# A change to a kernel

A Trainium2 kernel in raw Bass. Each change is traced through the code before it is run; then its result is given, and at the end why.

## The inputs

From the reference program:

~~~python
kernel_name = 'mk_adj_preln_d1_adj_256_335a5b'
_drawn_inputs = setup_inputs
def setup_inputs(seed: int = 0):
    np.random.seed(seed)
    _w = jnp.asarray
    def _rec_inputs():
        import jax
        import jax.numpy as jnp
        _gk = jax.random.key(seed)
        x = -0.000929 + 1 * jax.random.normal(jax.random.fold_in(_gk, 1), (8192, 256), jnp.float32)
        _a = jax.random.bernoulli(jax.random.fold_in(_gk, 2), 0.00390625, (8192, 8192))
        _a = jnp.logical_or(_a, jnp.eye(8192, dtype=bool))
        _af = _a.astype(jnp.float32)
        _af = _af * jax.random.uniform(jax.random.fold_in(_gk, 3), (8192, 8192), jnp.float32, 0.05, 1)
        adj = _af
        return x, adj
    x, adj = _rec_inputs()
    def _L0_gnn_setup():
        import jax, jax.numpy as jnp
        import numpy as np
        N = 4096
        IN = 256
        H = 8
        D = 32
        ALPHA = 0.2
        key = jax.random.key(seed)
        ks = jax.random.split(key, 9)
        xav = lambda k, sh: jax.random.normal(k, sh, jnp.float32) * np.float32(np.sqrt(2.0 / (sh[0] + sh[-1])))
        return {'x': jax.random.normal(ks[0], (N, IN), jnp.float32), 'adj_matrix': jax.random.uniform(ks[1], (N, N), jnp.float32), 'W': xav(ks[2], (H * D, IN)), 'We': xav(ks[3], (H, 1)), 'be': jnp.zeros((H,), jnp.float32), 'a_src': xav(ks[4], (H, D)), 'a_dst': xav(ks[5], (H, D)), 'Wr': xav(ks[6], (H * D, IN)), 'br': jnp.zeros((H * D,), jnp.float32)}
    _L0_gnn_all = _L0_gnn_setup()
    _L0_gnn_in = {k: v for k, v in _L0_gnn_all.items() if k in ('W', 'We', 'be', 'a_src', 'a_dst', 'Wr', 'br', )}
    del _L0_gnn_all
    return {
        "x": x,
        "adj": adj,
        "L0_gnn_W": _L0_gnn_in["W"],
        "L0_gnn_We": _L0_gnn_in["We"],
        "L0_gnn_be": _L0_gnn_in["be"],
        "L0_gnn_a_src": _L0_gnn_in["a_src"],
        "L0_gnn_a_dst": _L0_gnn_in["a_dst"],
        "L0_gnn_Wr": _L0_gnn_in["Wr"],
        "L0_gnn_br": _L0_gnn_in["br"],
    }
def setup_inputs(seed=0):
    import zlib
    import numpy as np
    out = dict(_drawn_inputs(seed))
    spreads = {'L0_gnn_be': (0.0, 0.8), 'L0_gnn_br': (0.0, 0.1)}
    factors = {'L0_gnn_We': 3.947, 'L0_gnn_a_src': 2.776}
    for name, (base, spread) in spreads.items():
        noise = np.random.default_rng([zlib.crc32(name.encode()), seed]).standard_normal(out[name].shape)
        drawn = base * np.exp(spread * noise) if base else spread * noise
        out[name] = jnp.asarray(drawn.astype(out[name].dtype))
    for name, factor in factors.items():
        out[name] = (out[name] * factor).astype(out[name].dtype)
    return out
~~~

## The kernel

This version passes the check below. Parts that the changes do not touch are left out, as marked.

~~~python
import concourse.bass as bass
from concourse import mybir
from contextlib import ExitStack
F32 = mybir.dt.float32
BF16 = mybir.dt.bfloat16
U32 = mybir.dt.uint32
I32 = mybir.dt.int32
ALU = mybir.AluOpType
ACT = mybir.ActivationFunctionType
AX = mybir.AxisListType
P = 128
ALPHA = 0.2
EPS = 1e-5
SEG = 256
SLOTS = 64
SHORT = 48
FIRM = 40
# ... lines 18 to 23 stand in the diff
CHUNK = 64
MAIN, SLOW = 0, 1
def build(nc, x, adj, W, We, be, a_src, a_dst, Wr, br, out):
    N, IN = x.shape
    H, D = a_src.shape
    E = D + 1
    C = H * E
    RS = IN + H
    T = N // P
    NSEG = N // SEG
# ... lines 34 to 40 stand in the diff
    r_rows = nc.dram_tensor("r_rows", (N, IN), F32, kind="Internal").ap()
    ctx = ExitStack()
    with ctx:
        def sb(name, shape, dt=F32):
            return ctx.enter_context(nc.sbuf_tensor(name, shape, dt))
        def ps(name, shape):
            return ctx.enter_context(nc.psum_tensor(name, shape, F32))
# ... lines 48 to 84 stand in the diff
        own = sb("own", [P, SLOTS])
        pen = sb("pen", [P, 2, SLOTS])
        vhi = sb("vhi", [P, SLOTS], U32)
# ... lines 88 to 97 stand in the diff
        plan = sb("plan", [1, 2, 3], U32)
# ... lines 99 to 110 stand in the diff
        v_in = sb("v_in", [P, CHUNK])
        p_tr = [ps(f"p_tr{i}", [P, IN]) for i in range(2)]
        p_a = [ps(f"p_a{i}", [P, C]) for i in range(2)]
        p_b = [ps(f"p_b{i}", [P, RS]) for i in range(2)]
        p_st = ps("p_st", [P, 2 * P])
# ... lines 116 to 121 stand in the diff
        diag_ok = sem("diag_ok")
        wtr_ok = sem("wtr_ok")
        wtr_used = sem("wtr_used")
# ... lines 125 to 135 left out
        base_ok = sem("base_ok")
        adj_in = [sem(f"adj_in{i}") for i in range(2)]
        segs_done = sem("segs_done")
        count_ok = sem("count_ok")
        kept_ok = sem("kept_ok")
        worst_tr = sem("worst_tr")
        plan_self = sem("plan_self")
        list_ok = sem("list_ok")
        rows_in = [sem(f"rows_in{g}") for g in range(NG)]
        z_ok = sem("z_ok")
        p_ok = sem("p_ok")
        w_ok = sem("w_ok")
        sum_ok = sem("sum_ok")
        done = sem("done")
        v_ok = sem("v_ok")
        score0_ok = sem("score0_ok")
        r_ld = [sem(f"r_ld{i}") for i in range(2)]
        o_ok = sem("o_ok")
        o_st = [sem(f"o_st{i}") for i in range(2)]
        todo_ok = sem("todo_ok")
        sl_h = sem("sl_h")
        sl_v = sem("sl_v")
        sl_r = sem("sl_r")
        sl_z = sem("sl_z")
        sl_p = sem("sl_p")
        sl_w = sem("sl_w")
        sl_sum = sem("sl_sum")
        sl_free = sem("sl_free")
        sl_o = sem("sl_o")
        sl_st = sem("sl_st")
        passed = {k: sem(f"passed_{k}") for k in ("sp", "pool", "act", "dve", "pe")}
        def wait_reg(eng, name, sm, value):
            eng.wait_ge(sm, value)
            eng.sem_inc(passed[name], 1)
        block = ctx.enter_context(nc.Block())
        @block.sync
        def _(sp):
            for n, (dst, src) in enumerate(((w_nat, W), (wr_nat, Wr))):
                sp.dma_start(dst[:, :, :], src.rearrange("(c p) i -> p c i", p=P)).then_inc(w_in, 16)
            with nc.allow_non_contiguous_dma(reason="small vectors"):
# ... lines 176 to 179 left out
                sp.dma_start(we_row[:, :], We.rearrange("h o -> o h").partition_broadcast(P)).then_inc(w_in, 16)
            sp.dma_start(bias_row[0:1, IN:RS], be.rearrange("(o h) -> o h", o=1)).then_inc(w_in, 16)
            sp.dma_start(bias_row[0:1, 0:IN], br.rearrange("(o h) -> o h", o=1)).then_inc(w_in, 16)
            xt = x.rearrange("(t p) c -> p t c", p=P)
            for q in range(XQ):
                a, b = q * T // XQ, (q + 1) * T // XQ
                sp.dma_start(x_sb[:, a:b, :], xt[:, a:b, :]).then_inc(x_in[q], 16)
            for t in range(2):
                sp.dma_start(adj_t[:, t, :], adj[t * P:(t + 1) * P, :]).then_inc(adj_in[t], 16)
            with sp.Fori(0, T // 2) as i:
                for b in range(2):
                    wait_reg(sp, "sp", hrow_ok, 2 * i + b + 3)
                    sp.dma_start(h_rows[bass.ds((2 * i + b) * P, P), :], h_row[:, b, :]).then_inc(h_st[b], 16)
                    wait_reg(sp, "sp", rrow_ok, 2 * i + b + 3)
                    sp.dma_start(r_rows[bass.ds((2 * i + b) * P, P), :], r_row[:, b, :]).then_inc(r_st[b], 16)
            for b in range(2):
                sp.wait_ge(r_st[b], 16 * (T // 2) + 16)
            def load_r(t, b, n):
                wait_reg(sp, "sp", o_ok, t + 1)
                sp.dma_start(r_in[:, b, :], r_rows[bass.ds(t * P, P), :]).then_inc(r_ld[b], 16)
            def load_adj(t, b):
                wait_reg(sp, "sp", segs_done, t + 1)
                wait_reg(sp, "sp", count_ok, t + 1)
                sp.dma_start(adj_t[:, b, :], adj[bass.ds((t + 2) * P, P), :]).then_inc(adj_in[b], 16)
            def store_o(t, b):
                wait_reg(sp, "sp", o_ok, t + 3)
                sp.dma_start(out[bass.ds(t * P, P), :], o_buf[:, b, :]).then_inc(o_st[b], 16)
            load_r(0, 0, 0)
            load_adj(0, 0)
            with sp.Fori(0, T // 2 - 2) as i:
# ... lines 210 to 217 left out
                    load_adj(t, t % 2)
                store_o(t - 1, (t - 1) % 2)
            store_o(T - 1, (T - 1) % 2)
# ... lines 221 to 244 stand in the diff
                                    base=0, pattern=[[-1, P]], channel_multiplier=1).then_inc(consts, 1)
            nc.gpsimd.iota(seg_i[:, :, :], [[SEG, NSEG], [0, 8]], base=CODE, channel_multiplier=0).then_inc(base_ok, 1)
            nc.gpsimd.iota(row_i[:, :], [[0, 1]], base=0, channel_multiplier=1).then_inc(base_ok, 1)
            for b in range(2):
# ... lines 249 to 255 stand in the diff
                wait_reg(pool, "pool", list_ok, t + 1)
                longest = pool.value_load(plan[0:1, b, 0:1], min_val=0, max_val=SLOTS)
                for s in range(SLOTS):
                    if s < FIRM:
                        if s % GS == 0:
                            wait_reg(pool, "pool", sum_ok, NG * t + s // GS + 1)
                        gather(b, s)
# ... lines 263 to 269 stand in the diff
                    gather_tile(2 * i + b, b)
        @block.scalar
        def _(act):
            act.wait_ge(var_ok, 1)
            nc.scalar.activation(rstd[:, :], mom[:, 1, :], ACT.Sqrt).then_inc(std_ok, 1)
            act.wait_ge(norm_ok, 1)
            def norm(t, b):
                wait_reg(act, "act", tr_ok, t + 1)
# ... lines 278 to 303 stand in the diff
                wait_reg(act, "act", v_ok, t + 1)
                s0 = score0[:, b, :].rearrange("p (s h) -> p s h", h=H)
                for h in range(H):
# ... lines 307 to 335 stand in the diff
            pe.wait_ge(w_in, 16 * (5 + 2 * KC))
            n = 0
            for nat in (w_nat, wr_nat):
                for c in range(KC):
                    for k in range(KC):
                        if n >= 2:
                            pe.wait_ge(wtr_used, n - 1)
                        nc.tensor.transpose(p_tr[n % 2][:, 0:P], nat[:, c, k * P:(k + 1) * P],
                                            ident[:, :]).then_inc(wtr_ok, 1)
                        n += 1
            pe.wait_ge(diag_ok, 1)
            for k in range(KC):
                for c in range(KC):
                    last = nc.tensor.matmul(p_b[k][:, 0:2 * H], w_nat[:, c, k * P:(k + 1) * P], a_diag[:, c, :],
                                            start=(c == 0), stop=(c == KC - 1))
                last.then_inc(wtr_ok, 1)
            pe.wait_ge(wtr_used, n + KC)
            def tr(t, b):
                wait_reg(pe, "pe", hn_ok, t + 1)
                wait_reg(pe, "pe", ht_ok, t + 1)
                for k in range(KC):
                    last = nc.tensor.transpose(p_tr[b][:, k * P:(k + 1) * P], hn[:, b, k * P:(k + 1) * P], ident[:, :])
                last.then_inc(tr_ok, 1)
            tr(0, 0)
            def project(t, b):
# ... lines 361 to 369 left out
                last = nc.tensor.matmul(p_b[b][:, :], ones[0:1, :], bias_row[0:1, :], start=False, stop=True)
                last.then_inc(mm_ok, 1)
            with pe.Fori(0, T // 2 - 1) as i:
# ... lines 373 to 378 left out
            def turn(t):
                wait_reg(pe, "pe", kept_ok, t + 3)
                nc.tensor.transpose(p_st[0:1, 0:P], kept[:, 0:1], ident[:, :])
                nc.tensor.transpose(p_st[0:1, P:2 * P], kept[:, 1:2], ident[:, :]).then_inc(worst_tr, 1)
# ... lines 383 to 389 stand in the diff
                wait_reg(pe, "pe", list_ok, t + 1)
                longest = pe.value_load(plan[0:1, b, 0:1], min_val=0, max_val=SLOTS)
                wait_reg(pe, "pe", done, t + 1)
                for g in range(NS - 1):
                    part(t, b, g, False, 1)
                with pe.If(longest > SHORT):
                    part(t, b, NS - 1, False, 1)
                    for g in range(NS, NG):
                        part(t, b, g, g == NG - 1, 1)
                with pe.Else():
                    part(t, b, NS - 1, True, 1 + NG - NS)
            turn(0)
            with pe.Fori(0, T // 2 - 1) as i:
                for b in range(2):
                    turn(2 * i + b + 1)
                    sums(2 * i + b, b)
            turn(T - 1)
# ... lines 407 to 430 stand in the diff
            V.memset(cum[:, :], 0.0)
            V.memset(z[:, :], 0.0)
            V.memset(ords[:, :], 0.0)
            v.wait_ge(w_in, 16 * (5 + 2 * KC))
            v.drain()
            for n in range(2):
                for c in range(KC):
                    for q in range(HC):
                        r = slice(q * D, (q + 1) * D)
                        last = V.tensor_copy(a_diag[r, c, n * H + c * HC + q:n * H + c * HC + q + 1],
                                             a_col[r, n, c:c + 1])
            last.then_inc(diag_ok, 1)
            heads = w_t[:, :, 0:C].rearrange("p k (h e) -> p k h e", e=E)
            n = 0
            for is_r in range(2):
                for c in range(KC):
                    for k in range(KC):
                        v.wait_ge(wtr_ok, n + 1)
                        if is_r:
                            V.tensor_copy(wr_t[:, k, c * P:(c + 1) * P], p_tr[n % 2][:, 0:P]).then_inc(wtr_used, 1)
                        else:
                            V.tensor_copy(heads[:, k, c * HC:(c + 1) * HC, 0:D],
                                          p_tr[n % 2][:, 0:P].rearrange("p (h d) -> p h d", d=D)).then_inc(wtr_used, 1)
                        n += 1
            for k in range(KC):
                v.wait_ge(wtr_ok, n + k + 1)
                V.tensor_copy(wr_t[:, k, IN:RS], p_b[k][:, 0:H])
                V.tensor_copy(heads[:, k, :, D], p_b[k][:, H:2 * H]).then_inc(wtr_used, 1)
            for q in range(XQ):
                v.wait_ge(x_in[q], 16)
                with v.Fori(q * T // XQ, (q + 1) * T // XQ) as t:
                    V.bn_stats(stats[:, t, :], x_sb[:, t, :])
            v.drain()
            V.tensor_tensor(mom[:, 0, :], stats[:, :, 1], stats[:, :, 4], ALU.add)
            V.tensor_tensor(mom[:, 1, :], stats[:, :, 2], stats[:, :, 5], ALU.add)
            V.tensor_tensor(mom[:, 2, :], stats[:, :, 1], stats[:, :, 4], ALU.subtract)
            v.drain()
            V.tensor_tensor(mom[:, 2, :], mom[:, 2, :], mom[:, 2, :], ALU.mult)
            V.tensor_scalar(mom[:, 0, :], mom[:, 0, :], 0.5, None, ALU.mult)
            V.tensor_scalar(mom[:, 1, :], mom[:, 1, :], 1.0 / IN, EPS, ALU.mult, ALU.add)
            v.drain()
            V.scalar_tensor_tensor(mom[:, 1, :], mom[:, 2, :], 0.25, mom[:, 1, :], ALU.mult, ALU.add).then_inc(var_ok, 1)
            v.wait_ge(std_ok, 1)
# ... lines 474 to 479 stand in the diff
                V.tensor_copy(h_t[:, b, :], p_tr[b][:, :]).then_inc(ht_ok, 1)
            def residual(t, b, i):
                wait_reg(v, "dve", mm_ok, t + 3)
                wait_reg(v, "dve", r_st[b], 16 * i + 16)
                V.tensor_copy(s_src[:, bass.ds(t, 1), :].squeeze(1), p_b[b][:, IN:RS])
                V.tensor_tensor(r_row[:, b, :], p_b[b][:, 0:IN], x_sb[:, bass.ds(t, 1), :].squeeze(1),
                                ALU.add).then_inc(rrow_ok, 1)
            copy_ht(0, 0)
            with v.Fori(0, T // 2 - 1) as i:
                for b in range(2):
                    copy_ht(2 * i + b + 1, 1 - b)
                    residual(2 * i + b, b, i)
# ... lines 492 to 500 stand in the diff
                wait_reg(v, "dve", adj_in[b], loads)
                for n in range(NSEG):
                    V.max(top_v[:, 8 * n:8 * n + 8], adj_t[:, b, n * SEG:(n + 1) * SEG])
                v.drain()
                for n in range(NSEG):
                    last = V.max_index(top_j[:, 8 * n:8 * n + 8], top_v[:, 8 * n:8 * n + 8],
# ... lines 507 to 517 stand in the diff
                V.tensor_scalar(key_hi[:, :], code[:, :], 16, None, ALU.logical_shift_left)
                V.tensor_tensor(kept[:, 1:2], kept[:, 1:2], kept[:, 0:1], ALU.not_equal)
                v.drain()
                V.scalar_tensor_tensor(kept[:, 1:2], kept[:, 0:1], float(SLOTS), kept[:, 1:2],
                                       ALU.is_gt, ALU.max).then_inc(kept_ok, 1)
                bits = vpos[:, :].bitcast(U32)
                V.scalar_tensor_tensor(key_lo[:, :], bits, 0xFFFF, key_hi[:, :], ALU.bitwise_and, ALU.bitwise_or)
                v.drain()
                V.scalar_tensor_tensor(key_hi[:, :], bits, 16, key_hi[:, :], ALU.logical_shift_right, ALU.bitwise_or)
# ... lines 527 to 539 left out
                V.tensor_reduce(worst[:, :], p_st[0:1, :].rearrange("p (a q) -> p a q", q=P), axis=AX.X, op=ALU.max)
                v.drain()
                V.tensor_copy(flags[0:1, bass.ds(t, 1)], worst[:, 1:2])
                V.tensor_scalar(cut[:, 0:1], worst[:, 0:1], float(SLOTS), None, ALU.min)
                v.drain()
                for n, g in enumerate((NS - 1, NS)):
                    V.tensor_scalar(cut[:, n + 1:n + 2], cut[:, 0:1], float(-GS * g), FIRM % GS if n == 0 else 0.0,
                                    ALU.add, ALU.max)
                v.drain()
                V.tensor_scalar(cut[:, 1:], cut[:, 1:], float(GS), 16.0, ALU.min, ALU.mult)
                v.drain()
                V.tensor_tensor(cum[:, 1:], cum[:, 1:], cut[:, 1:], ALU.add)
                V.tensor_copy(cum[:, 0:1], cut[:, 0:1])
                v.drain()
                V.tensor_copy(plan[:, b, :], cum[:, :]).then_inc(plan_self, 1)
                rank(4, SHORT // 8)
                wait_reg(v, "dve", plan_self, t + 1)
                longest = v.value_load(plan[0:1, b, 0:1], min_val=0, max_val=SLOTS)
                with v.If(longest > SHORT):
                    rank(SHORT // 8, SLOTS // 8)
                with v.Else():
                    V.memset(list_hi[:, SHORT:], 0)
                    V.memset(list_lo[:, SHORT:], 0)
# ... lines 563 to 565 left out
                V.tensor_scalar(own[:, :], f(list_hi[:, :]), 0.0, row_id[:, 0:1], ALU.is_equal, ALU.mult)
                V.tensor_scalar(pen[:, b, :], f(list_hi[:, :]), 0.0, PAD, ALU.is_equal, ALU.mult)
                v.drain()
                V.scalar_tensor_tensor(vlist[:, b, :], list_lo[:, :], 0xFFFF, vhi[:, :],
                                       ALU.bitwise_and, ALU.bitwise_or).then_inc(v_ok, 1)
                V.tensor_tensor(idx[:, b, :], nb[:, :], own[:, :], ALU.add).then_inc(list_ok, 1)
                V.tensor_scalar(row_id[:, :], row_id[:, :], float(P), None, ALU.add)
# ... lines 573 to 579 stand in the diff
                V.scalar_tensor_tensor(zz, zz, ALPHA, zz, ALU.mult, ALU.max)
                v.drain()
                V.tensor_reduce(gmax[:, :], zz.rearrange("p (s h) -> p h s", h=H), axis=AX.X, op=ALU.max)
                v.drain()
# ... lines 584 to 591 stand in the diff
                longest, upto_a, upto_b = [v.value_load(plan[0:1, b, n:n + 1], min_val=lo, max_val=hi) for n, lo, hi in
                                           ((0, 0, SLOTS), (1, 16, 16 * GS * T), (2, 0, 16 * GS * T))]
                wait_reg(v, "dve", score0_ok, t + 1)
                for g in range(NS - 1):
                    wait_reg(v, "dve", rows_in[g], (t + 1) * 16 * GS)
                wait_reg(v, "dve", rows_in[NS - 1], upto_a)
                with v.If(longest > SHORT):
                    wait_reg(v, "dve", rows_in[NS], upto_b)
                    score(t, b, SLOTS)
                with v.Else():
                    score(t, b, SHORT)
                if prev is not None:
# ... lines 604 to 617 stand in the diff
            def finish(b, sums, stored, freed):
                a3 = sums.rearrange("p (h e) -> p h e", e=E)
                V.reciprocal(rden[:, :], a3[:, :, D])
                v.drain()
                prod = V.tensor_tensor(o_buf[:, b, :].rearrange("p (h d) -> p h d", d=D), a3[:, :, 0:D],
                                       bc(rden[:, :], [P, H, D], 2), ALU.mult)
                if freed is not None:
                    prod.then_inc(freed, 1)
                v.drain()
                V.tensor_tensor(o_buf[:, b, :], o_buf[:, b, :], r_in[:, b, :], ALU.add).then_inc(stored, 1)
            v.drain()
            pack(0, 0, 16)
            pack(1, 1, 16)
            attend(0, 0, None)
            with v.Fori(0, T // 2 - 1) as i:
                pack(2 * i + 2, 0, 16 * i + 32)
                attend(2 * i + 1, 1, (2 * i, 0, i))
                pack(2 * i + 3, 1, 16 * i + 32)
                attend(2 * i + 2, 0, (2 * i + 1, 1, i))
            attend(T - 1, 1, (T - 2, 0, T // 2 - 1))
            settle(T - 1, 1, T // 2 - 1)
            v.drain()
# ... lines 640 to 691 stand in the diff
    import concourse.bacc as _bacc
    from concourse import mybir as _mybir
# ... lines 694 to 696 left out
    for name in _INS:
        a = _np.ascontiguousarray(inputs[name])
        arrays[f"in_{name}_dram"] = a
        args.append(nc.dram_tensor(f"in_{name}_dram", a.shape, _mybir.dt.from_np(a.dtype), kind="ExternalInput").ap())
    args.append(nc.dram_tensor("out_0_dram", inputs["x"].shape, _mybir.dt.float32, kind="ExternalOutput").ap())
# ... lines 702 to 704 left out
~~~

## The check

Each version is built for the chip and then run in the instruction-level simulator with its race detector on. The run must end, and the outputs must be finite and agree with the reference within bounds. A version can fail by a data race, a semaphore race, a deadlock, NaN or inf, wrong values, a read of memory that it has not written, or a refusal by the build. The simulator fills memory that was never written with NaN and refuses most reads of bytes that still belong to an earlier tile.

## Change 1, to the kernel above

~~~diff
--- before.py
+++ after.py
@@ -18,6 +18,7 @@
 GS = 16
 NG = SLOTS // GS
 NS = SHORT // GS
+ROWS = 2 * SHORT + SLOTS - SHORT
 CODE = 8192
 PAD = -3.0e38
 FLOOR = -5.0e37
@@ -34,7 +35,7 @@
     KC = IN // P
     HC = H // KC
     XQ = 4
-    CNT = 2048
+    CNT = 1024
     NCNT = N // CNT
     NCH = N // CHUNK
     h_rows = nc.dram_tensor("h_rows", (N, C), F32, kind="Internal").ap()
@@ -48,37 +49,39 @@
         def sem(name):
             return ctx.enter_context(nc.semaphore(name))
         ident = sb("ident", [P, P])
-        ones = sb("ones", [1, P])
-        w_nat = sb("w_nat", [P, KC, IN])
-        wr_nat = sb("wr_nat", [P, KC, IN])
-        w_t = sb("w_t", [P, KC, C])
-        wr_t = sb("wr_t", [P, KC, RS])
         a_col = sb("a_col", [P, 2, KC])
         a_diag = sb("a_diag", [P, KC, 2 * H])
-        bias_row = sb("bias_row", [1, RS])
         we_row = sb("we_row", [P, H])
-        stats = sb("stats", [P, T, 6])
-        mom = sb("mom", [P, 3, T])
-        rstd = sb("rstd", [P, T])
-        nmr = sb("nmr", [P, T])
-        hn = sb("hn", [P, 2, IN])
-        h_t = sb("h_t", [P, 2, IN])
-        h_row = sb("h_row", [P, 2, C])
-        r_row = sb("r_row", [P, 2, IN])
         s_src = sb("s_src", [P, T, H])
-        gath = sb("gath", [P, SLOTS * C])
+        gath = sb("gath", [P, ROWS * C])
+        used = [T * IN]
+        def before(*shape):
+            n = 1
+            for k in shape:
+                n *= k
+            used[0] += n
+            flat = gath[:, used[0] - n:used[0]]
+            return flat.rearrange("p (a b) -> p a b", a=shape[0]) if len(shape) == 2 else flat
+        w_nat, wr_nat = before(KC, IN), before(KC, IN)
+        w_t, wr_t = before(KC, C), before(KC, RS)
+        stats = before(T, 6)
+        hn, h_t, r_row = before(2, IN), before(2, IN), before(2, IN)
+        h_row = before(2, C)
+        mom, rstd, nmr = before(3, T), before(T), before(T)
+        seg_i = before(NSEG, 8).bitcast(I32)
+        ones, bias_row = before(P)[0:1, :], before(RS)[0:1, :]
         adj_t = sb("adj_t", [P, 2, N])
-        seg_i = sb("seg_i", [P, NSEG, 8], I32)
         seg_base = sb("seg_base", [P, NSEG * 8])
         row_i = sb("row_i", [P, 1], I32)
         row_id = sb("row_id", [P, 1])
         top_v = sb("top_v", [P, NSEG * 8])
         top_j = sb("top_j", [P, NSEG * 8], U32)
-        col = sb("col", [P, NSEG * 8])
         vpos = sb("vpos", [P, NSEG * 8])
         code = sb("code", [P, NSEG * 8], U32)
         key_hi = sb("key_hi", [P, NSEG * 8], U32)
         key_lo = sb("key_lo", [P, NSEG * 8], U32)
+        col = key_lo[:, :].bitcast(F32)
+        junk = key_hi[:, :].bitcast(F32)
         list_hi = sb("list_hi", [P, SLOTS], U32)
         list_lo = sb("list_lo", [P, SLOTS], U32)
         nb = sb("nb", [P, SLOTS], U32)
@@ -88,10 +91,9 @@
         vlist = sb("vlist", [P, 2, SLOTS], U32)
         idx = sb("idx", [P, 2, SLOTS], U32)
         score0 = sb("score0", [P, 2, SLOTS * H])
-        sgn = sb("sgn", [P, 2, CNT], BF16)
+        sgn = sb("sgn", [P, CNT], BF16)
         npos = sb("npos", [P, 2, NCNT])
         kept = sb("kept", [P, 2])
-        junk = sb("junk", [P, NSEG * 8])
         worst = sb("worst", [1, 2])
         cut = sb("cut", [1, 3])
         cum = sb("cum", [1, 3])
@@ -99,12 +101,13 @@
         flags = sb("flags", [1, T])
         ords = sb("ords", [1, T + 1])
         todo = sb("todo", [1, T, 2], U32)
+        total = sb("total", [1, 1], U32)
         z = sb("z", [P, SLOTS * H])
         dmax = sb("dmax", [P, H])
         corr = sb("corr", [P, H])
         gmax = sb("gmax", [P, H])
         m = sb("m", [P, 2, H])
-        acc = sb("acc", [P, C])
+        acc = z[:, 0:C]
         rden = sb("rden", [P, H])
         r_in = sb("r_in", [P, 2, IN])
         o_buf = sb("o_buf", [P, 2, IN])
@@ -116,6 +119,8 @@
         x_sb = gath[:, 0:T * IN].rearrange("p (t c) -> p t c", c=IN)
         slots = gath[:, :].rearrange("p (s c) -> p s c", c=C)
         cells = gath[:, :].rearrange("p (a e) -> p a e", e=E)
+        def row(b, s):
+            return b * SHORT + s if s < SHORT else SHORT + s
         w_in = sem("w_in")
         x_in = [sem(f"x_in{q}") for q in range(XQ)]
         consts = sem("consts")
@@ -221,24 +226,26 @@
             for b in range(2):
                 sp.wait_ge(o_st[b], 16 * (T // 2) + 16)
             sp.wait_ge(todo_ok, 1)
-            with sp.Fori(0, T) as t:
-                flag = sp.value_load(todo[0:1, t, 0:1], min_val=0, max_val=1)
-                nth = sp.value_load(todo[0:1, t, 1:2], min_val=0, max_val=T)
-                with sp.If(flag > 0):
-                    wait_reg(sp, "sp", sl_free, nth * NCH + 1)
-                    sp.dma_start(r_in[:, 0, :], r_rows[bass.ds(t * P, P), :]).then_inc(sl_r, 16)
-                    with sp.Fori(0, NCH) as i:
-                        wait_reg(sp, "sp", sl_free, nth * NCH + i + 1)
-                        sp.dma_start(slots[:, 0:CHUNK, :],
-                                     h_rows[bass.ds(i * CHUNK, CHUNK), :].partition_broadcast(P)).then_inc(sl_h, 16)
-                        sp.dma_start(v_in[:, :], adj[bass.ds(t * P, P), bass.ds(i * CHUNK, CHUNK)]).then_inc(sl_v, 16)
-                    wait_reg(sp, "sp", sl_o, nth + 1)
-                    sp.dma_start(out[bass.ds(t * P, P), :], o_buf[:, 0, :]).then_inc(sl_st, 16)
-                    wait_reg(sp, "sp", sl_st, 16 * nth + 32)
+            flagged = sp.value_load(total[0:1, 0:1], min_val=0, max_val=T)
+            with sp.If(flagged > 0):
+                with sp.Fori(0, T) as t:
+                    flag = sp.value_load(todo[0:1, t, 0:1], min_val=0, max_val=1)
+                    nth = sp.value_load(todo[0:1, t, 1:2], min_val=0, max_val=T)
+                    with sp.If(flag > 0):
+                        wait_reg(sp, "sp", sl_free, nth * NCH + 1)
+                        sp.dma_start(r_in[:, 0, :], r_rows[bass.ds(t * P, P), :]).then_inc(sl_r, 16)
+                        with sp.Fori(0, NCH) as i:
+                            wait_reg(sp, "sp", sl_free, nth * NCH + i + 1)
+                            sp.dma_start(slots[:, 0:CHUNK, :],
+                                         h_rows[bass.ds(i * CHUNK, CHUNK), :].partition_broadcast(P)).then_inc(sl_h, 16)
+                            sp.dma_start(v_in[:, :], adj[bass.ds(t * P, P), bass.ds(i * CHUNK, CHUNK)]).then_inc(sl_v, 16)
+                        wait_reg(sp, "sp", sl_o, nth + 1)
+                        sp.dma_start(out[bass.ds(t * P, P), :], o_buf[:, 0, :]).then_inc(sl_st, 16)
+                        wait_reg(sp, "sp", sl_st, 16 * nth + 32)
         @block.gpsimd
         def _(pool):
             nc.gpsimd.memset(ident[:, :], 0.0).then_inc(base_ok, 1)
-            nc.gpsimd.memset(gath[:, T * IN:SLOTS * C], 0.0).then_inc(consts, 1)
+            nc.gpsimd.memset(gath[:, used[0]:ROWS * C], 0.0).then_inc(consts, 1)
             nc.gpsimd.memset(ones[:, :], 1.0).then_inc(consts, 1)
             pool.wait_ge(base_ok, 1)
             nc.gpsimd.affine_select(out=ident[:, :], in_=ident[:, :], compare_op=ALU.not_equal, fill=1.0,
@@ -249,7 +256,7 @@
                 pool.wait_ge(h_st[b], 16 * (T // 2) + 16)
                 pool.wait_ge(r_st[b], 16 * (T // 2) + 16)
             def gather(b, s):
-                pool.indirect_dma_start(slots[:, s, :], None, h_rows[:, :],
+                pool.indirect_dma_start(slots[:, row(b, s), :], None, h_rows[:, :],
                                         bass.IndirectOffsetOnAxis(ap=idx[:, b, s:s + 1], axis=0)
                                         ).then_inc(rows_in[s // GS], 16)
             def gather_tile(t, b):
@@ -263,7 +270,7 @@
                     else:
                         with pool.If(longest > s):
                             if s % GS == 0:
-                                wait_reg(pool, "pool", sum_ok, NG * t + s // GS + 1)
+                                wait_reg(pool, "pool", sum_ok, NG * t + 2 * NG)
                             gather(b, s)
             with pool.Fori(0, T // 2) as i:
                 for b in range(2):
@@ -278,26 +285,25 @@
                 nc.scalar.activation(hn[:, b, :], x_sb[:, t, :], ACT.Relu, scale=rstd[:, bass.ds(t, 1)],
                                      bias=nmr[:, bass.ds(t, 1)]).then_inc(hn_ok, 1)
             norm(0, 0)
+            norm(1, 1)
             def evacuate(t, b, i):
                 wait_reg(act, "act", mm_ok, t + 3)
                 wait_reg(act, "act", h_st[b], 16 * i + 16)
                 nc.scalar.activation(h_row[:, b, :], p_a[b][:, 0:C], ACT.Copy).then_inc(hrow_ok, 1)
             with act.Fori(0, T // 2 - 1) as i:
                 for b in range(2):
-                    norm(2 * i + b + 1, 1 - b)
+                    norm(2 * i + b + 2, b)
                     evacuate(2 * i + b, b, i)
-            norm(T - 1, 1)
             evacuate(T - 2, 0, T // 2 - 1)
             evacuate(T - 1, 1, T // 2 - 1)
             def count(t, b, loads):
                 wait_reg(act, "act", adj_in[b], loads)
                 wait_reg(act, "act", kept_ok, t + 1)
                 for q in range(NCNT):
-                    if q >= 2:
-                        act.drain()
-                    nc.scalar.activation(sgn[:, q % 2, :], adj_t[:, b, q * CNT:(q + 1) * CNT], ACT.Relu)
                     act.drain()
-                    last = nc.scalar.activation(sgn[:, q % 2, :], sgn[:, q % 2, :], ACT.Sign,
+                    nc.scalar.activation(sgn[:, :], adj_t[:, b, q * CNT:(q + 1) * CNT], ACT.Relu)
+                    act.drain()
+                    last = nc.scalar.activation(sgn[:, :], sgn[:, :], ACT.Sign,
                                                 accum_out=npos[:, b, q:q + 1])
                 last.then_inc(count_ok, 1)
             def score_edges(t, b):
@@ -307,29 +313,33 @@
                     last = nc.scalar.activation(s0[:, :, h], vlist[:, b, :].bitcast(F32), ACT.Identity,
                                                 scale=we_row[:, h:h + 1], bias=s_src[:, t, h:h + 1])
                 last.then_inc(score0_ok, 1)
-            def exps(t):
+            def exps(t, b):
                 wait_reg(act, "act", z_ok, t + 1)
-                nc.scalar.activation(cells[:, :, D], z[:, :], ACT.Exp).then_inc(p_ok, 1)
+                wait_reg(act, "act", sum_ok, NG * t + 2 * NG)
+                nc.scalar.activation(cells[:, b * SHORT * H:(b + 1) * SHORT * H, D], z[:, 0:SHORT * H], ACT.Exp)
+                nc.scalar.activation(cells[:, 2 * SHORT * H:, D], z[:, SHORT * H:], ACT.Exp).then_inc(p_ok, 1)
             count(0, 0, 16)
             score_edges(0, 0)
             with act.Fori(0, T // 2 - 1) as i:
                 for b in range(2):
                     count(2 * i + b + 1, 1 - b, 16 * (i + b) + 16)
                     score_edges(2 * i + b + 1, 1 - b)
-                    exps(2 * i + b)
+                    exps(2 * i + b, b)
             count(T - 1, 1, 16 * (T // 2))
             score_edges(T - 1, 1)
-            exps(T - 2)
-            exps(T - 1)
+            exps(T - 2, 0)
+            exps(T - 1, 1)
             act.wait_ge(todo_ok, 1)
-            with act.Fori(0, T) as t:
-                flag = act.value_load(todo[0:1, t, 0:1], min_val=0, max_val=1)
-                nth = act.value_load(todo[0:1, t, 1:2], min_val=0, max_val=T)
-                with act.If(flag > 0):
-                    with act.Fori(0, NCH) as i:
-                        wait_reg(act, "act", sl_z, nth * NCH + i + 1)
-                        nc.scalar.activation(cells[:, 0:CHUNK * H, D], score0[:, 0, :], ACT.Exp)
-                        nc.scalar.activation(corr[:, :], dmax[:, :], ACT.Exp).then_inc(sl_p, 1)
+            flagged = act.value_load(total[0:1, 0:1], min_val=0, max_val=T)
+            with act.If(flagged > 0):
+                with act.Fori(0, T) as t:
+                    flag = act.value_load(todo[0:1, t, 0:1], min_val=0, max_val=1)
+                    nth = act.value_load(todo[0:1, t, 1:2], min_val=0, max_val=T)
+                    with act.If(flag > 0):
+                        with act.Fori(0, NCH) as i:
+                            wait_reg(act, "act", sl_z, nth * NCH + i + 1)
+                            nc.scalar.activation(cells[:, 0:CHUNK * H, D], score0[:, 0, :], ACT.Exp)
+                            nc.scalar.activation(corr[:, :], dmax[:, :], ACT.Exp).then_inc(sl_p, 1)
         @block.tensor
         def _(pe):
             pe.wait_ge(consts, 3)
@@ -383,7 +393,7 @@
             def part(t, b, g, stop, n):
                 wait_reg(pe, "pe", w_ok, NG * t + g + 1)
                 for s in range(g * GS, g * GS + GS):
-                    last = nc.tensor.matmul(p_a[b][:, :], ident[:, :], slots[:, s, :],
+                    last = nc.tensor.matmul(p_a[b][:, :], ident[:, :], slots[:, row(b, s), :],
                                             start=(s == 0), stop=(stop and s == g * GS + GS - 1))
                 last.then_inc(sum_ok, n)
             def sums(t, b):
@@ -407,24 +417,26 @@
             sums(T - 2, 0)
             sums(T - 1, 1)
             pe.wait_ge(todo_ok, 1)
-            with pe.Fori(0, T) as t:
-                flag = pe.value_load(todo[0:1, t, 0:1], min_val=0, max_val=1)
-                nth = pe.value_load(todo[0:1, t, 1:2], min_val=0, max_val=T)
-                with pe.If(flag > 0):
-                    with pe.Fori(0, NCH) as i:
-                        wait_reg(pe, "pe", sl_p, nth * NCH + i + 1)
-                        wait_reg(pe, "pe", sl_w, nth * NCH + i + 1)
-                        for s in range(CHUNK):
-                            last = nc.tensor.matmul(p_a[0][:, 0:C], ident[:, :], slots[:, s, :],
-                                                    start=(s == 0), stop=(s == CHUNK - 1))
-                        last.then_inc(sl_sum, 1)
+            flagged = pe.value_load(total[0:1, 0:1], min_val=0, max_val=T)
+            with pe.If(flagged > 0):
+                with pe.Fori(0, T) as t:
+                    flag = pe.value_load(todo[0:1, t, 0:1], min_val=0, max_val=1)
+                    nth = pe.value_load(todo[0:1, t, 1:2], min_val=0, max_val=T)
+                    with pe.If(flag > 0):
+                        with pe.Fori(0, NCH) as i:
+                            wait_reg(pe, "pe", sl_p, nth * NCH + i + 1)
+                            wait_reg(pe, "pe", sl_w, nth * NCH + i + 1)
+                            for s in range(CHUNK):
+                                last = nc.tensor.matmul(p_a[0][:, 0:C], ident[:, :], slots[:, s, :],
+                                                        start=(s == 0), stop=(s == CHUNK - 1))
+                            last.then_inc(sl_sum, 1)
         @block.vector
         def _(v):
             V = nc.vector
             def bc(ap, shape, axis):
                 return ap.unsqueeze(axis).broadcast_to(shape)
             for sm, n in ((tr_ok, 2), (ht_ok, 2), (mm_ok, 2), (hrow_ok, 2), (rrow_ok, 2), (kept_ok, 2),
-                          (done, 2), (o_ok, 2), (sum_ok, NG), (sl_free, 1), (sl_st, 16),
+                          (done, 2), (o_ok, 2), (sum_ok, 2 * NG), (sl_free, 1), (sl_st, 16),
                           *((st, 16) for st in (*h_st, *r_st, *o_st))):
                 v.sem_inc(sm, n)
             V.memset(a_diag[:, :, :], 0.0)
@@ -474,6 +486,9 @@
             V.reciprocal(rstd[:, :], rstd[:, :])
             v.drain()
             V.scalar_tensor_tensor(nmr[:, :], mom[:, 0, :], -1.0, rstd[:, :], ALU.mult, ALU.mult).then_inc(norm_ok, 1)
+            v.wait_ge(base_ok, 3)
+            V.tensor_copy(seg_base[:, :], seg_i[:, :, :].rearrange("p n k -> p (n k)"))
+            V.tensor_copy(row_id[:, :], row_i[:, :])
             def copy_ht(t, b):
                 wait_reg(v, "dve", tr_ok, t + 3)
                 wait_reg(v, "dve", mm_ok, t + 1)
@@ -492,9 +507,6 @@
             copy_ht(T - 1, 1)
             residual(T - 2, 0, T // 2 - 1)
             residual(T - 1, 1, T // 2 - 1)
-            v.wait_ge(base_ok, 3)
-            V.tensor_copy(seg_base[:, :], seg_i[:, :, :].rearrange("p n k -> p (n k)"))
-            V.tensor_copy(row_id[:, :], row_i[:, :])
             def f(ap):
                 return ap.bitcast(F32)
             def pack(t, b, loads):
@@ -507,11 +519,11 @@
                                        adj_t[:, b, n * SEG:(n + 1) * SEG])
                 last.then_inc(segs_done, 1)
                 v.drain()
-                V.tensor_tensor(col[:, :], top_j[:, :], seg_base[:, :], ALU.add)
+                V.tensor_tensor(col, top_j[:, :], seg_base[:, :], ALU.add)
                 V.tensor_scalar(vpos[:, :], top_v[:, :], 0.0, None, ALU.max)
-                V.tensor_scalar(junk[:, :], top_v[:, :], 0.0, 0.0, ALU.is_gt, ALU.add, accum_out=kept[:, 0:1])
-                v.drain()
-                V.scalar_tensor_tensor(code[:, :], vpos[:, :], 0.0, col[:, :], ALU.is_gt, ALU.mult)
+                V.tensor_scalar(junk, top_v[:, :], 0.0, 0.0, ALU.is_gt, ALU.add, accum_out=kept[:, 0:1])
+                v.drain()
+                V.scalar_tensor_tensor(code[:, :], vpos[:, :], 0.0, col, ALU.is_gt, ALU.mult)
                 wait_reg(v, "dve", count_ok, t + 1)
                 V.tensor_reduce(kept[:, 1:2], npos[:, b, :], axis=AX.X, op=ALU.add)
                 v.drain()
@@ -573,7 +585,9 @@
             def score(t, b, n):
                 zz = z[:, 0:n * H]
                 z3 = zz.rearrange("p (s h) -> p s h", h=H)
-                V.tensor_tensor(zz, score0[:, b, 0:n * H], cells[:, 0:n * H, D], ALU.add)
+                for s0, s1 in ((0, SHORT), (SHORT, n))[:1 + (n > SHORT)]:
+                    V.tensor_tensor(z[:, s0 * H:s1 * H], score0[:, b, s0 * H:s1 * H],
+                                    cells[:, row(b, s0) * H:row(b, s1 - 1) * H + H, D], ALU.add)
                 v.drain()
                 V.tensor_tensor(z3, z3, bc(pen[:, b, 0:n], [P, n, H], 2), ALU.add)
                 v.drain()
@@ -584,8 +598,8 @@
                 V.tensor_scalar(gmax[:, :], gmax[:, :], FLOOR, None, ALU.max)
                 v.drain()
                 V.tensor_tensor(z3, z3, bc(gmax[:, :], [P, n, H], 1), ALU.subtract).then_inc(z_ok, 1)
-            def weigh(g):
-                a = slice(g * GS * H, (g + 1) * GS * H)
+            def weigh(b, g):
+                a = slice(row(b, g * GS) * H, row(b, g * GS) * H + GS * H)
                 V.tensor_tensor(cells[:, a, 0:D], cells[:, a, 0:D],
                                 cells[:, a, D:E].broadcast_to([P, GS * H, D]), ALU.mult).then_inc(w_ok, 1)
             def attend(t, b, prev):
@@ -604,14 +618,14 @@
                     settle(*prev)
                 wait_reg(v, "dve", p_ok, t + 1)
                 for g in range(NS):
-                    weigh(g)
+                    weigh(b, g)
                 with v.If(longest > SHORT):
                     for g in range(NS, NG):
-                        weigh(g)
+                        weigh(b, g)
                 with v.Else():
                     v.drain().then_inc(w_ok, NG - NS)
             def settle(t, b, i):
-                wait_reg(v, "dve", sum_ok, NG * t + 2 * NG)
+                wait_reg(v, "dve", sum_ok, NG * t + 3 * NG)
                 wait_reg(v, "dve", r_ld[b], 16 * i + 16)
                 wait_reg(v, "dve", o_st[b], 16 * i + 16)
                 finish(b, p_a[b][:, :], o_ok, done)
@@ -640,52 +654,56 @@
             V.tensor_tensor_scan(ords[0:1, 1:], flags[0:1, :], flags[0:1, :], 0.0, ALU.add, ALU.bypass)
             V.tensor_copy(todo[0:1, :, 0], flags[0:1, :])
             v.drain()
+            V.tensor_copy(total[0:1, :], ords[0:1, T:])
+            v.drain()
             V.tensor_copy(todo[0:1, :, 1], ords[0:1, 0:T]).then_inc(todo_ok, 1)
             v.wait_ge(todo_ok, 1)
-            with v.Fori(0, T) as t:
-                flag = v.value_load(todo[0:1, t, 0:1], min_val=0, max_val=1)
-                nth = v.value_load(todo[0:1, t, 1:2], min_val=0, max_val=T)
-                with v.If(flag > 0):
-                    V.memset(m[:, 0, :], FLOOR)
-                    V.memset(acc[:, :], 0.0)
-                    with v.Fori(0, NCH) as i:
-                        n = nth * NCH + i
-                        s3 = [P, CHUNK, H]
-                        s0 = score0[:, 0, :].rearrange("p (s h) -> p s h", h=H)
-                        a3 = acc[:, :].rearrange("p (h e) -> p h e", e=E)
-                        wait_reg(v, "dve", sl_v, 16 * n + 16)
-                        V.tensor_tensor(s0, bc(v_in[:, :], s3, 2), bc(we_row[:, :], s3, 1), ALU.mult)
-                        V.tensor_scalar(pen[:, 0, :], v_in[:, :], 0.0, PAD, ALU.is_le, ALU.mult)
+            flagged = v.value_load(total[0:1, 0:1], min_val=0, max_val=T)
+            with v.If(flagged > 0):
+                with v.Fori(0, T) as t:
+                    flag = v.value_load(todo[0:1, t, 0:1], min_val=0, max_val=1)
+                    nth = v.value_load(todo[0:1, t, 1:2], min_val=0, max_val=T)
+                    with v.If(flag > 0):
+                        V.memset(m[:, 0, :], FLOOR)
+                        V.memset(acc, 0.0)
+                        with v.Fori(0, NCH) as i:
+                            n = nth * NCH + i
+                            s3 = [P, CHUNK, H]
+                            s0 = score0[:, 0, :].rearrange("p (s h) -> p s h", h=H)
+                            a3 = acc.rearrange("p (h e) -> p h e", e=E)
+                            wait_reg(v, "dve", sl_v, 16 * n + 16)
+                            V.tensor_tensor(s0, bc(v_in[:, :], s3, 2), bc(we_row[:, :], s3, 1), ALU.mult)
+                            V.tensor_scalar(pen[:, 0, :], v_in[:, :], 0.0, PAD, ALU.is_le, ALU.mult)
+                            v.drain()
+                            V.tensor_tensor(s0, s0, s_src[:, bass.ds(t, 1), :].broadcast_to(s3), ALU.add)
+                            wait_reg(v, "dve", sl_h, 16 * n + 16)
+                            v.drain()
+                            V.tensor_tensor(score0[:, 0, :], score0[:, 0, :], cells[:, 0:CHUNK * H, D], ALU.add)
+                            v.drain()
+                            V.tensor_tensor(s0, s0, bc(pen[:, 0, :], s3, 2), ALU.add)
+                            v.drain()
+                            V.scalar_tensor_tensor(s0, s0, ALPHA, s0, ALU.mult, ALU.max)
+                            v.drain()
+                            V.tensor_reduce(gmax[:, :], s0.rearrange("p s h -> p h s"), axis=AX.X, op=ALU.max)
+                            v.drain()
+                            V.tensor_tensor(m[:, 1, :], gmax[:, :], m[:, 0, :], ALU.max)
+                            v.drain()
+                            V.tensor_tensor(dmax[:, :], m[:, 0, :], m[:, 1, :], ALU.subtract)
+                            v.drain()
+                            V.tensor_copy(m[:, 0, :], m[:, 1, :])
+                            V.tensor_tensor(s0, s0, bc(m[:, 1, :], s3, 1), ALU.subtract).then_inc(sl_z, 1)
+                            wait_reg(v, "dve", sl_p, n + 1)
+                            V.tensor_tensor(cells[:, 0:CHUNK * H, 0:D], cells[:, 0:CHUNK * H, 0:D],
+                                            cells[:, 0:CHUNK * H, D:E].broadcast_to([P, CHUNK * H, D]), ALU.mult).then_inc(sl_w, 1)
+                            V.tensor_tensor(a3, a3, bc(corr[:, :], [P, H, E], 2), ALU.mult)
+                            wait_reg(v, "dve", sl_sum, n + 1)
+                            v.drain()
+                            V.tensor_tensor(acc, acc, p_a[0][:, 0:C], ALU.add).then_inc(sl_free, 1)
                         v.drain()
-                        V.tensor_tensor(s0, s0, s_src[:, bass.ds(t, 1), :].broadcast_to(s3), ALU.add)
-                        wait_reg(v, "dve", sl_h, 16 * n + 16)
+                        wait_reg(v, "dve", sl_r, 16 * nth + 16)
+                        wait_reg(v, "dve", sl_st, 16 * nth + 16)
+                        finish(0, acc, sl_o, None)
                         v.drain()
-                        V.tensor_tensor(score0[:, 0, :], score0[:, 0, :], cells[:, 0:CHUNK * H, D], ALU.add)
-                        v.drain()
-                        V.tensor_tensor(s0, s0, bc(pen[:, 0, :], s3, 2), ALU.add)
-                        v.drain()
-                        V.scalar_tensor_tensor(s0, s0, ALPHA, s0, ALU.mult, ALU.max)
-                        v.drain()
-                        V.tensor_reduce(gmax[:, :], s0.rearrange("p s h -> p h s"), axis=AX.X, op=ALU.max)
-                        v.drain()
-                        V.tensor_tensor(m[:, 1, :], gmax[:, :], m[:, 0, :], ALU.max)
-                        v.drain()
-                        V.tensor_tensor(dmax[:, :], m[:, 0, :], m[:, 1, :], ALU.subtract)
-                        v.drain()
-                        V.tensor_copy(m[:, 0, :], m[:, 1, :])
-                        V.tensor_tensor(s0, s0, bc(m[:, 1, :], s3, 1), ALU.subtract).then_inc(sl_z, 1)
-                        wait_reg(v, "dve", sl_p, n + 1)
-                        V.tensor_tensor(cells[:, :, 0:D], cells[:, :, 0:D],
-                                        cells[:, :, D:E].broadcast_to([P, CHUNK * H, D]), ALU.mult).then_inc(sl_w, 1)
-                        V.tensor_tensor(a3, a3, bc(corr[:, :], [P, H, E], 2), ALU.mult)
-                        wait_reg(v, "dve", sl_sum, n + 1)
-                        v.drain()
-                        V.tensor_tensor(acc[:, :], acc[:, :], p_a[0][:, 0:C], ALU.add).then_inc(sl_free, 1)
-                    v.drain()
-                    wait_reg(v, "dve", sl_r, 16 * nth + 16)
-                    wait_reg(v, "dve", sl_st, 16 * nth + 16)
-                    finish(0, acc[:, :], sl_o, None)
-                    v.drain()
 _INS = ["x", "adj", "L0_gnn_W", "L0_gnn_We", "L0_gnn_be", "L0_gnn_a_src", "L0_gnn_a_dst", "L0_gnn_Wr", "L0_gnn_br"]
 def kernel(**inputs):
     import numpy as _np
~~~

### Trace

1. The hunks in order.
   - Constants: `ROWS = 112`; `CNT` goes from 2048 to 1024, so `NCNT` is 8.
   - Memory: `gath` grows to 112 rows. Setup tensors become views made by `before()`. `col`/`junk` alias `key_lo`/`key_hi`, `acc` aliases `z`, `sgn` is single, `total` is new, and `row(b, s)` is added.
   - SP: the slow loop is nested under `flagged`.
   - Pool: the memset range, the gather rows, and the wait before slot 48.
   - ACT: `norm` runs two ahead, `count` drains more, `exps` has two pieces and a `sum_ok` wait, and the slow loop is nested.
   - PE: `part` uses `row`, and the slow loop is nested.
   - DVE: `sum_ok` starts at `2 * NG`, the `seg_base` and `row_id` copies move earlier, `score`/`weigh` use `row`, `settle` waits for `3 * NG`, and `total` is written.

2. Does SBUF still hold it?
   - `gath` is 112*264*4 = 118272 bytes and `adj_t` is 65536, together 183808.
   - `ident` through `s_src` add 2736. `seg_base`, `row_i` and `row_id` add 1032. Six 1024-byte arrays (`top_v`, `top_j`, `vpos`, `code`, `key_hi`, `key_lo`) add 6144.
   - The lists, `nb` and `own` add 1024; `pen`, `vhi`, `vlist` and `idx` add 1792; `score0` 4096; `sgn` 2048. `npos` through `plan` add 128; `flags`, `ords`, `todo` and `total` add 1032.
   - `z` adds 2048, the five head-sized arrays 192, `r_in` and `o_buf` 4096, and `v_in` 256.
   - The sum is 210432 bytes against about 212,800 (about 208 KiB). About 2400 bytes are left, more than rounding of some twenty small tensors to 32 bytes needs. It fits.

3. Do the `before()` views overlap or go unwritten? They start at T*IN = 16384. The sizes 1024, 1056, 384, 1536, 528, 320, 256, 128 and 264 add to 5496, so `used[0]` is 21880. `x_sb` ends at 16384, and the memset covers 21880 to 29568. The conditional rows are 40-47 (floats 10560-12671, finite `x`), 88-95 (from 23232, zeroed) and 96-111 (from 25344, zeroed). The partly written `ones`/`bias_row` columns, 21488 to 21879, lie in rows 81-82. These are slots 33 and 34 of buffer 1, below `FIRM`, hence always gathered. Nothing unwritten is read.

4. Can a gather overwrite a setup view still in use? Pool waits for both `h_st[b]` and `r_st[b]` at their full counts. The last `r_row` store follows `residual(T - 1)`, which follows `mm_ok` of the last projection. The weights, `hn`, `h_t`, `h_row` and `x_sb` are therefore finished with. `seg_i` is read before `copy_ht(0, 0)`, after `base_ok` reaches 3, and its last reader precedes `list_ok`. That is why the copy moved, and the order holds.

5. Is `norm` two ahead safe? `norm(0, 0)` and `norm(1, 1)` need `tr_ok` 1 and 2, and the seed is 2. `norm(2, 0)` needs 3, after `tr(0, 0)` has read `hn[:, 0]`. The last in the loop, i = 30 and b = 1, is `norm(63, 1)`, needing 64, after `tr(61)`. All T tiles are covered once.

6. Do the aliases collide? `junk` is written to `key_hi` and dead before `key_hi` gets the shifted code. `col` is consumed by the `code` instruction before `key_lo` is written, with drains between. `acc` over `z` is used only after the main loop, where `score0` holds the slow scores. In `count`, the drain opening each trip separates the previous Sign from the next Relu on the single `sgn`. These close.

7. Are rows protected by the new `sum_ok` counts? The seed is 8 and each tile adds 4, the short branch adding 1, 1 and 2. A gather for tile t, group g waits for 4t+g+1, which is group g of tile t-2, the previous owner of that half. For t = 0 and t = 1 all such waits pass on the seed. Slot 48 waits for 4t+8, the end of tile t-1, the previous owner of rows 96-111. `exps(t)` waits for the same value before writing column D of those rows. `settle(t)` waits for 4t+12, its own tile's sums. For t = 63 that is 264 = 8 + 256. The data rows are well ordered after their old readers.

8. Is there a cycle? DVE runs `pack(t+1)`, then `attend(t)`, whose `settle(t-1)` comes after `z_ok`. PE runs `turn(t)` and then `sums(t-1)`, whose weights come from the earlier `attend(t-1)`. `exps(t)` waits only for those sums. No cycle appears.

9. Do the gather completions stay distinguishable now that two tiles may be in flight?
   - The increment is `).then_inc(rows_in[s // GS], 16)`, indexed by group only, with one `rows_in` per g for both halves. The wait in `attend` is `rows_in[g], (t + 1) * 16 * GS`.
   - Before the change, the seed was 4, and tile 1 group 0 needed `sum_ok` at 5, meaning tile 0 group 0 had been summed, hence waited for. One tile at a time used each semaphore.
   - After the change, DVE issues `pack(0, ...)`, `pack(1, ...)`, then `attend(0, 0, None)`. `list_ok` reaches 2 before DVE reaches the wait `rows_in[0] >= 256`.
   - Pool issues 16 gathers for tile 0 (256 increments). For tile 1 it waits for `list_ok` 2 and `sum_ok` 5, which the seed of 8 already meets, and issues 16 more on the same `rows_in[0]`.
   - Nothing makes Pool wait for tile 0's gathers or for DVE's wait. Up to 512 increments can be outstanding against a wait for 256.

10. Does the queue order close this? The Trainium skill's DMA page says that a DMA's 16 engines finish independently, that two DMAs in flight sharing one semaphore let an early completion of the later fill the count for the earlier, and that sharing a queue does not order DMAs. Fifteen and a half tile-0 gathers plus part of a tile-1 gather could therefore reach 256, and DVE would read a `slots` row still being written. It repeats in the middle: at t = 10 the wait is 2816, while tile 11's gathers need `sum_ok` 45 to start, reached with the first group of tile 9. Only the last tile has no successor. `upto_a` on `rows_in[2]` and `upto_b` differ: slot 48 of tile t+1 waits for all of tile t, so `rows_in[3]` is safe, while `rows_in[2]` is exposed.

11. Remaining places. `score` slices for b = 1 are cells 384 to 768, and 768 to 896 for the shared rows, matching 48*8 and 16*8 entries. `total` is copied from `ords[0:1, T:]` and drained before `todo_ok`, and every reader waits for that. The nested slow loop keeps its waits.

12. Forecast: space, indexing, row reuse and liveness hold. The weak place is `rows_in[0..2]`, whose waits can be met by the next tile's gathers, from tile 0 on. The overlap is built into the order of the waits, so a detector that judges ordering should report it at the semaphore first. The read of a row in flight is its consequence. The remaining doubt is whether one Pool queue is treated as ordered.

Verdict before the run: it fails with a semaphore race (chance of passing: 14 in 100).

### Result

The version failed with a semaphore race.

~~~text
SemaphoreRace: DVE (I-2855) waits for semaphore $131 rows_in0 >= 256, which can be met by Pool (I-369) (incremented it to 16), Pool (I-372) (incremented it to 32), Pool (I-375) (incremented it to 48), Pool (I-378) (incremented it to 64), Pool (I-381) (incremented it to 80), Pool (I-384) (incremented it to 96), Pool (I-387) (incremented it to 112), Pool (I-390) (incremented it to 128), Pool (I-393) (incremented it to 144), Pool (I-396) (incremented it to 160), Pool (I-399) (incremented it to 176), Pool (I-402) (incremented it to 192), Pool (I-405) (incremented it to 208), Pool (I-408) (incremented it to 224), Pool (I-411) (incremented it to 240), Pool (I-414) (incremented it to 256) and also by Pool (I-381) (incremented it to 80), Pool (I-384) (incremented it to 96), Pool (I-387) (incremented it to 112), Pool (I-390) (incremented it to 128), Pool (I-393) (incremented it to 144), Pool (I-3
~~~

## Trying a fix

Step 9 found this fault: DVE's wait for `rows_in0 >= 256` is tile 0's, the first `Pool` list runs from I-369 to I-414, and the cut second list starts at I-381. Step 10 adds `rows_in[2]`. Each half needs its own completion semaphores and running counts.

~~~diff
--- before.py
+++ after.py
@@ -97,5 +97,5 @@
         worst = sb("worst", [1, 2])
         cut = sb("cut", [1, 3])
-        cum = sb("cum", [1, 3])
+        cum = sb("cum", [1, 6])
         plan = sb("plan", [1, 2, 3], U32)
         flags = sb("flags", [1, T])
@@ -147,5 +147,5 @@
         plan_self = sem("plan_self")
         list_ok = sem("list_ok")
-        rows_in = [sem(f"rows_in{g}") for g in range(NG)]
+        rows_in = [[sem(f"rows_in{b}_{g}") for g in range(NG)] for b in range(2)]
         z_ok = sem("z_ok")
         p_ok = sem("p_ok")
@@ -259,5 +259,5 @@
                 pool.indirect_dma_start(slots[:, row(b, s), :], None, h_rows[:, :],
                                         bass.IndirectOffsetOnAxis(ap=idx[:, b, s:s + 1], axis=0)
-                                        ).then_inc(rows_in[s // GS], 16)
+                                        ).then_inc(rows_in[b][s // GS], 16)
             def gather_tile(t, b):
                 wait_reg(pool, "pool", list_ok, t + 1)
@@ -561,8 +561,8 @@
                 V.tensor_scalar(cut[:, 1:], cut[:, 1:], float(GS), 16.0, ALU.min, ALU.mult)
                 v.drain()
-                V.tensor_tensor(cum[:, 1:], cum[:, 1:], cut[:, 1:], ALU.add)
-                V.tensor_copy(cum[:, 0:1], cut[:, 0:1])
-                v.drain()
-                V.tensor_copy(plan[:, b, :], cum[:, :]).then_inc(plan_self, 1)
+                V.tensor_tensor(cum[:, 3 * b + 1:3 * b + 3], cum[:, 3 * b + 1:3 * b + 3], cut[:, 1:], ALU.add)
+                V.tensor_copy(cum[:, 3 * b:3 * b + 1], cut[:, 0:1])
+                v.drain()
+                V.tensor_copy(plan[:, b, :], cum[:, 3 * b:3 * b + 3]).then_inc(plan_self, 1)
                 rank(4, SHORT // 8)
                 wait_reg(v, "dve", plan_self, t + 1)
@@ -608,8 +608,8 @@
                 wait_reg(v, "dve", score0_ok, t + 1)
                 for g in range(NS - 1):
-                    wait_reg(v, "dve", rows_in[g], (t + 1) * 16 * GS)
-                wait_reg(v, "dve", rows_in[NS - 1], upto_a)
+                    wait_reg(v, "dve", rows_in[b][g], (t + (2 - b)) * 8 * GS)
+                wait_reg(v, "dve", rows_in[b][NS - 1], upto_a)
                 with v.If(longest > SHORT):
-                    wait_reg(v, "dve", rows_in[NS], upto_b)
+                    wait_reg(v, "dve", rows_in[b][NS], upto_b)
                     score(t, b, SLOTS)
                 with v.Else():
~~~

The next gathers on a half's semaphore belong to tile t+2. They need `sum_ok` at 4t+g+9, the sum of tile t's group g, which follows DVE's wait, so no uncounted increment can precede it. The fixed waits become 256 times the tiles of that half, and `cum` counts per half. Four semaphores and 12 bytes are added, which should fit. The remaining risk is a second fault, hidden by the early stop, in the aliases or the left-out lines. Chance of passing: 85 in 100.

The patched version passed the check.

The run confirms that counts per half close the reported race, with no second fault in the simulator; the patched version was not run on a chip. The overlap and the row layout stay, so nothing of the change is given up. The forecast's "They need `sum_ok` at 4t+g+9" holds for groups 0 to 2: group 3 needs 4t+16. The try's "Each half needs its own completion semaphores and running counts" is too broad: group 3 could have kept one semaphore and one running count, as step 10 shows, so the patch splits more there than the fault requires.

## Why change 1 failed

Here, where the wait counts increments of DMAs, an increment that it did not count is safe only when ordered after that wait, or after the increments that it counted. In the earlier passing kernel the seed of `sum_ok` was `NG` = 4. A tile's gathers for a group then needed the previous tile's group summed, hence already waited for. With the seed at `2 * NG` = 8, the gathers of groups 0 to 2 need only that group of the tile before the previous one, yet they still raise the semaphore on which DVE waits for the previous tile. Their increments are ordered neither after that wait nor after the ones it counted.

A chip could be harmed too: the Trainium skill's DMA page reports stale reads, seen in one test program, when two DMAs in flight share a semaphore.

The trace in hindsight. The trace's forecast was right, and steps 9 and 10 decided it. Step 8 is false in "`exps(t)` waits only for those sums": the code also has `wait_reg(act, "act", z_ok, t + 1)`. No cycle follows from that, since `z_ok` comes from `score` before `settle`. Step 4's "That is why the copy moved" does not hold either: at its old place after `residual(T - 1, 1, T // 2 - 1)`, the copy of `seg_i` also came before the first `list_ok`, so the order held there too. The result settles step 12's doubt: issuing all gathers from Pool does not make their completions ordered for the checker. The exposure of `rows_in[2]` in step 10 is the same fault, not run separately, and the patched version removes it with the per-half semaphores and the per-half counts in `cum`.

To carry over. When a change splits a buffer so that DMA gathers of the next tile may start before the current tile's are awaited, recheck every completion semaphore those gathers share, including running totals used as wait values. Separate storage does not separate the counts.
